# A change to a kernel

A Trainium2 kernel in raw Bass. Each change is traced through the code before it is run; then its result is given, and at the end why.

## The inputs

From the reference program:

~~~python
kernel_name = 'mk_flamingo_gated_d1_seqx_r4_0bcec6'
~~~

The reference program's inputs, by name, type and shape:

~~~text
x: float32 [2, 512, 1024]
ctx_4096: float32 [2, 1024, 1024]
g_xattn: float32 [1]
g_ffn: float32 [1]
L0_xattn_x1_scale: float32 [1]
L0_xattn_x1_zp: float32 [1]
L0_xattn_x2_scale: float32 [1]
L0_xattn_x2_zp: float32 [1]
L0_ffn_W_base: float32 [1024, 1024]
L0_ffn_b_base: float32 [1024]
L0_ffn_W_gate: float32 [8, 1024]
L0_ffn_W_thr: float32 [1024]
L0_ffn_b_thr: float32 [1]
L0_ffn_A_w: float32 [8, 16, 1024]
L0_ffn_B_w: float32 [8, 1024, 16]
~~~

## The kernel

This version passes the check below. Parts that the changes do not touch are left out, as marked.

~~~python
from contextlib import ExitStack
import concourse.bass as bass
from concourse import mybir
F32 = mybir.dt.float32
F32R = mybir.dt.float32r
BF16 = mybir.dt.bfloat16
FP16 = mybir.dt.float16
ALU = mybir.AluOpType
ACT = mybir.ActivationFunctionType
AX = mybir.AxisListType
P = 128
ROUND = 12582912.0
# ... lines 13 to 17 left out
def gated_block(nc, x, ctx_in, g_x, g_f, x1_scale, x1_zp, x2_scale, x2_zp,
                W_base, b_base, W_gate, W_thr, b_thr, A_w, B_w, out):
    B, S, D = x.shape
    O = W_base.shape[0]
    E, R, _ = A_w.shape
    assert E * R == P and O == D
    KT = D // P
    MT = S // P
    T = B * MT
    H = 512
    NH = D // H
    KH = KT // NH
    CPH = KT // 2
    CPB = NH * CPH
    G = P + E + 1
    GP = G + G % 2
    WC = GP + O
    NP = 3
    step = -(-WC // (2 * NP)) * 2
    piece = [(i * step, min((i + 1) * step, WC)) for i in range(NP)]
    outp = [(max(GP - a, 0), max(a - GP, 0), b - max(a, GP)) for a, b in piece]
    NS = 6
    NW = 3
    A1_AFTER = 3
    WH = O // P // NH
    chunks = [("ctx", c) for c in range(CPB)] + [("A", 0), ("gates", 0)]
    chunks += [("W", o) for o in range(O // P)] + [("B", 0)]
# ... lines 45 to 61 stand in the diff
    flip_no = {key: n for n, key in enumerate(flips)}
    flip_bank_of, before_in_bank, last_in_bank = {}, {}, {}
    for n, key in enumerate(flips):
# ... lines 65 to 73 stand in the diff
    copies = [k for k in flips if k[0] == "q1"]
    reads = [k for k in flips if k[0] != "q1"]
    split_keys = [k for k in reads if k[0] not in ("rows", "cols")]
    copy_no = {key: n for n, key in enumerate(copies)}
    read_no = {key: n for n, key in enumerate(reads)}
    split_no = {key: n for n, key in enumerate(split_keys)}
    works = [("q", t) for t in range(MT)] + [("n", 0), ("n", 1), ("q", MT), ("q", MT + 1), ("n", 2)]
    works += [("q", MT + 2), ("q", MT + 3)] + [("n", t) for t in range(3, T)]
    work_no = {key: n for n, key in enumerate(works)}
    es = ExitStack()
    with es:
        def sb(name, shape, dt=F32):
            return es.enter_context(nc.sbuf_tensor(name, shape, dt))
        def sem(name):
            return es.enter_context(nc.semaphore(name))
        xs = sb("xs", [P, T, D])
        q2 = sb("q2", [P, KT, D], BF16)
        ring = sb("ring", [P, NS, 2 * H])
        work = sb("work", [P, NW, D])
        q1 = sb("q1", [P, 2, D], BF16)
        q1T = sb("q1T", [P, KT, S], BF16)
        WTh = sb("WTh", [P, KT, WC], F32R)
        WTl = sb("WTl", [P, KT, WC], F32R)
        BTh = sb("BTh", [P, O], F32R)
        BTl = sb("BTl", [P, O], F32R)
        lnTh = sb("lnTh", [P, 2, D], F32R)
        lnTl = sb("lnTl", [P, 2, D], F32R)
        hw = sb("hw", [P, P])
        hwTh = sb("hwTh", [P, P], F32R)
        hwTl = sb("hwTl", [P, P], F32R)
        colbc = sb("colbc", [P, D])
# ... lines 105 to 111 stand in the diff
        prm = sb("prm", [P, 8])
        con = sb("con", [P, 16])
        st = sb("st", [P, 2, T, 2, 6])
        mv = sb("mv", [P, 2, T, 2])
        cf = sb("cf", [P, 2, T, 5])
        rt = sb("rt", [P, T])
        gt = sb("gt", [P, 2, 64])
        bank = [es.enter_context(nc.psum_tensor(f"bank{i}", [P, H], F32)) for i in range(8)]
        S1, Z1, S2, Z2, GX, GF, BT_ = [prm[:, i:i + 1] for i in range(7)]
        (R1, R2, TGX, TGF, SS, CA, D1, D1C, RROW, BROW, NBT, Z1D, D2) = [con[:, i:i + 1] for i in range(13)]
        s_scales = sem("s_scales")
        s_param = sem("s_param")
        s_recip = sem("s_recip")
        s_bias = sem("s_bias")
        x_loaded = [sem(f"x_loaded{t}") for t in range(T)]
        slot_loaded = [sem(f"slot_loaded{s}") for s in range(NS)]
        s_ident = sem("s_ident")
        pool_step = sem("pool_step")
        dve_step = sem("dve_step")
        act_step = sem("act_step")
        s_tanh = sem("s_tanh")
        s_const = sem("s_const")
        moments = [sem("ln1_moments"), sem("ln2_moments")]
        coefs = [sem("ln1_coefs"), sem("ln2_coefs")]
        q1_affine = sem("q1_affine")
        q1_ready = sem("q1_ready")
        ctx_affine = sem("ctx_affine")
        q2_ready = sem("q2_ready")
        flipped = sem("flipped")
        flip_hi = sem("flip_hi")
        col_added = sem("col_added")
        flip_read = sem("flip_read")
# ... lines 144 to 150 stand in the diff
        max_ready = sem("max_ready")
        exp_ready = sem("exp_ready")
        hw_ready = sem("hw_ready")
        b_regrouped = sem("b_regrouped")
        base_part = sem("base_part")
        xb_ready = sem("xb_ready")
        out_part = sem("out_part")
        gates_loaded = sem("gates_loaded")
        s_stored = sem("s_stored")
        block = es.enter_context(nc.Block())
        def source(key):
            kind, n = key
            dst = ring[:, slot_of[key], :]
            if kind == "ctx":
                b, h, k2 = n // CPB, n % CPB // CPH, n % CPH
                src = ctx_in[b, 2 * k2 * P:2 * (k2 + 1) * P, h * H:(h + 1) * H].rearrange("(k p) n -> p k n", p=P)
                return dst.rearrange("p (k n) -> p k n", k=2), src
            if kind == "A":
                return dst, A_w.rearrange("e r d -> (e r) d")
            if kind == "W":
                return dst, W_base[n * P:(n + 1) * P, :]
            if kind == "B":
# ... lines 173 to 175 left out
        def _(sp):
            def load_x(t):
                b, m = t // MT, t % MT
                sp.dma_start(xs[:, t, :], x[b, m * P:(m + 1) * P, :]).then_inc(x_loaded[t], 16)
            def load(n):
                key = chunks[n]
                if n >= NS:
                    old = chunks[n - NS]
                    if old[0] == "ctx":
                        sp.wait_ge(q2_ready, old[1] + 1)
                    elif old[0] == "B":
                        sp.wait_ge(b_regrouped, 1)
                    else:
                        last = (old[0], old[1], 0 if old[0] == "gates" else 1)
                        sp.wait_ge(flipped, flip_no[last] + 1)
                s = slot_of[key]
                if key[0] == "gates":
# ... lines 193 to 203 left out
            n_first = len(chunks) - CPB
            for n in range(n_first):
                if n == CPB:
                    sp.dma_start(tb[:, :], b_base.rearrange("(a d) -> a d", a=1).to_broadcast([P, O])).then_inc(s_bias, 16)
                load(n)
            for t in range(MT, T):
# ... lines 210 to 212 left out
            for t in range(T):
                b, m = t // MT, t % MT
                if t < T - 1:
                    sp.wait_ge(out_part, NP * (t + 1))
                    sp.dma_start(out[b, m * P:(m + 1) * P, :], xs[:, t, :]).then_inc(s_stored, 16)
                else:
                    for i, (_, c, n) in enumerate(outp):
                        sp.wait_ge(out_part, NP * t + i + 1)
                        sp.dma_start(out[b, m * P:(m + 1) * P, c:c + n], xs[:, t, c:c + n]).then_inc(s_stored, 16)
            sp.wait_ge(s_stored, 16 * (T - 1 + NP))
        def arrived(eng, key):
            eng.wait_ge(slot_loaded[slot_of[key]], 16 * turn_of[key])
        def split_views(key):
            kind, n, i = key
            src = bank[flip_bank_of[key]]
            if kind == "hw":
                return src[:, 0:P], hwTh[:, :], hwTl[:, :]
            if kind == "ln":
                j = n % 2
                cols = slice(i * H, (i + 1) * H)
                return src[:, :], lnTh[:, j, cols], lnTl[:, j, cols]
            if kind == "B":
                v = [t_[:, :].rearrange("k (p j) -> k j p", j=8)[:, 4 * i:4 * i + 4, :] for t_ in (BTh, BTl)]
                return src[:, :].rearrange("k (j p) -> k j p", j=4), v[0], v[1]
            if kind == "gates":
                s = src[:, 0:KT * 16].rearrange("p (k c) -> p k c", k=KT)[:, :, 0:E + 1]
                return s, WTh[:, :, P:G], WTl[:, :, P:G]
            c0 = 0 if kind == "A" else GP + n * P
            s = src[:, :].rearrange("p (k c) -> p k c", k=KH)
            return s, WTh[:, i * KH:(i + 1) * KH, c0:c0 + P], WTl[:, i * KH:(i + 1) * KH, c0:c0 + P]
        def prod_bank(h, m):
            return ((3, 4, 5, 0), (3, 4, 1, 2))[h][m]
        @block.gpsimd
        def _(pool):
            n_step = [0]
            def link(ins):
                n_step[0] += 1
                ins.then_inc(pool_step, 1)
# ... lines 251 to 255 left out
            nc.gpsimd.memset(ones_b[:, :], 1.0).then_inc(s_ident, 1)
            nc.gpsimd.memset(ones_h[:, :], 1.0).then_inc(s_ident, 1)
# ... lines 258 to 261 left out
            def ln_coefs(i, t):
                pool.wait_ge(moments[i], t + 1)
                mean, var = mv[:, i, t, 0:1], mv[:, i, t, 1:2]
                ve, y, c, scale, bias = [cf[:, i, t, n:n + 1] for n in range(5)]
                link(nc.gpsimd.tensor_scalar(ve, var, EPS, None, ALU.add))
                link(nc.gpsimd.tensor_tensor(scale if i else y, ve, mhalf[:, :], ALU.pow))
                if i == 0:
                    link(nc.gpsimd.tensor_tensor(scale, y, R1, ALU.mult))
                    link(nc.gpsimd.tensor_tensor(c, mean, scale, ALU.mult))
                    nc.gpsimd.tensor_tensor(bias, Z1, c, ALU.subtract).then_inc(coefs[i], 1)
                else:
                    link(nc.gpsimd.tensor_tensor(c, mean, scale, ALU.mult))
                    nc.gpsimd.tensor_scalar(bias, c, -1.0, None, ALU.mult).then_inc(coefs[i], 1)
            n_add = [0]
            def sum_k(c):
                b, h, k2 = c // CPB, c % CPB // CPH, c % CPH
# ... lines 278 to 285 stand in the diff
                    for tile in tiles:
# ... lines 287 to 306 stand in the diff
            pool.wait_ge(s_scales, 4 * 16)
# ... lines 308 to 326 stand in the diff
                act.dma_start(prm[:, 2 * i + 1:2 * i + 2], p.rearrange("(a d) -> a d", a=1).to_broadcast([P, 1])
                              ).then_inc(s_scales, 16)
            for i, p in enumerate((g_x, g_f, b_thr)):
                act.dma_start(prm[:, 4 + i:5 + i], p.rearrange("(a d) -> a d", a=1).to_broadcast([P, 1])
                              ).then_inc(s_param, 16)
            def work_free(key):
                n = work_no[key]
                if n >= NW:
                    kind, t = works[n - NW]
                    if kind == "q":
                        act.wait_ge(q1_ready, t + 1)
                    else:
                        act.wait_ge(flipped, flip_no["ln", t, 1] + 1)
                return work[:, n % NW, :]
            def affine_q1(t):
                w = work_free(("q", t))
                act.wait_ge(coefs[0], t + 1)
                nc.scalar.activation(w, xs[:, t, :], ACT.Identity, bias=cf[:, 0, t, 4:5],
                                     scale=cf[:, 0, t, 3:4]).then_inc(q1_affine, 1)
            def affine_ctx(c):
                arrived(act, ("ctx", c))
                s = ring[:, slot_of["ctx", c], :]
                nc.scalar.activation(s, s, ACT.Identity, bias=Z2, scale=R2).then_inc(ctx_affine, 1)
            def add_row_term(t):
                if t % MT == 0:
                    act.wait_ge(flip_read, read_no["rows", t // MT] + 1)
                act.wait_ge(ln_ready, t + 1)
                nc.scalar.activation(xs[:, t, :], xs[:, t, :], ACT.Identity, bias=rt[:, t:t + 1],
                                     scale=1.0).then_inc(row_added, 1)
            def copy_q1T(t):
                m = t % MT
                act.wait_ge(flipped, flip_no["q1", t] + 1)
                if t >= MT and m == 0:
                    act.wait_ge(prod_ready, NH * MT)
                nc.scalar.copy(q1T[:, :, m * P:(m + 1) * P],
                               bank[flip_bank_of["q1", t]][:, :].bitcast(BF16).rearrange("p (k c) -> p k c", k=KT)
                               ).then_inc(q1T_copied, 1)
            def split_hi(key):
                act.wait_ge(flipped, flip_no[key] + 1)
                if key[0] == "ln" and key[1] >= 2:
                    act.wait_ge(base_part, NP * (key[1] - 1))
                if key[0] == "hw" and key[1]:
                    act.wait_ge(base_part, NP * key[1])
                src, hi, _ = split_views(key)
                nc.scalar.copy(hi, src).then_inc(flip_hi, 1)
            def normalise(t):
                w = work_free(("n", t))
                act.wait_ge(coefs[1], t + 1)
                nc.scalar.activation(w, xs[:, t, :], ACT.Identity, bias=cf[:, 1, t, 4:5],
                                     scale=cf[:, 1, t, 3:4]).then_inc(ln_ready, 1)
            def gate_exps(t):
                j = t % 2
                g = bank[3 * j]
                act.wait_ge(g_ready, t + 1)
                act.wait_ge(max_ready, t + 1)
                nc.scalar.activation(gt[:, j, 2:3], g[:, G - 1:G], ACT.Exp, bias=NBT, scale=-1.0).then_inc(exp_ready, 1)
                nc.scalar.activation(gt[:, j, 8:8 + E], g[:, P:P + E], ACT.Exp, bias=gt[:, j, 1:2],
# ... lines 384 to 394 stand in the diff
            nc.scalar.activation(TGF, GF, ACT.Tanh).then_inc(s_tanh, 1)
# ... lines 396 to 428 stand in the diff
                    affine_q1(MT)
                    affine_q1(MT + 1)
                if t + 2 == A1_AFTER:
                    for c in range(CPB, CPB + 2):
                        affine_ctx(c)
                    copy_q1T(MT)
# ... lines 435 to 444 stand in the diff
            n_step = [0]
            def link(ins):
                n_step[0] += 1
                ins.then_inc(dve_step, 1)
                dve.wait_ge(dve_step, n_step[0])
            def ln_moments(i, t):
                if i == 0:
                    dve.wait_ge(x_loaded[t], 16)
# ... lines 453 to 459 stand in the diff
                dve.wait_ge(dve_step, n_step[0])
                nc.vector.bn_aggr(mv[:, i, t, :], st[:, i, t, :, :].rearrange("p a b -> p (a b)")).then_inc(moments[i], 1)
            def round_q1(t):
                dve.wait_ge(q1_affine, t + 1)
                w = work[:, work_no["q", t] % NW, :]
                link(nc.vector.tensor_scalar(w, w, QMAX, 0.0, ALU.min, ALU.max))
                if t >= 2:
                    dve.wait_ge(flipped, flip_no["q1", t - 2] + 1)
                nc.vector.tensor_scalar(q1[:, t % 2, :], w, ROUND, ROUND + CENTRE,
                                        ALU.add, ALU.subtract).then_inc(q1_ready, 1)
            def round_ctx(c):
                b, h, k2 = c // CPB, c % CPB // CPH, c % CPH
                dve.wait_ge(ctx_affine, c + 1)
# ... lines 473 to 479 stand in the diff
                                        ROUND, ROUND + CENTRE, ALU.add, ALU.subtract).then_inc(q2_ready, 1)
            def row_term(b):
                dve.wait_ge(flipped, flip_no["rows", b] + 1)
                nc.vector.tensor_scalar(rt[:, b * MT:(b + 1) * MT], bank[flip_bank_of["rows", b]][:, 0:MT], RROW, BROW,
# ... lines 484 to 502 stand in the diff
                nc.vector.tensor_tensor(lo, src, hi.bitcast(F32), ALU.subtract).then_inc(flip_read, 1)
            def gate_max(t):
                j = t % 2
                dve.wait_ge(g_ready, t + 1)
                link(nc.vector.tensor_reduce(gt[:, j, 0:1], bank[3 * j][:, P:P + E], AX.X, ALU.max))
                nc.vector.tensor_scalar(gt[:, j, 1:2], gt[:, j, 0:1], -1.0, None, ALU.mult).then_inc(max_ready, 1)
            def gate_weights(t):
                j = t % 2
                g = gt[:, j, :]
                dve.wait_ge(exp_ready, 2 * (t + 1))
                link(nc.vector.tensor_scalar(g[:, 3:4], g[:, 2:3], 1.0, None, ALU.add))
                link(nc.vector.reciprocal(g[:, 5:7], g[:, 3:5]))
                link(nc.vector.tensor_scalar(g[:, 7:8], g[:, 5:6], MAX_THRESHOLD, None, ALU.mult))
                link(nc.vector.tensor_scalar(g[:, 16:16 + E], g[:, 8:8 + E], g[:, 6:7], g[:, 7:8],
                                             ALU.mult, ALU.subtract))
                link(nc.vector.tensor_scalar(g[:, 24:24 + E], g[:, 16:16 + E], 0.0, 0.0, ALU.max, ALU.add,
                                             accum_out=g[:, 32:33]))
                link(nc.vector.tensor_scalar(g[:, 33:34], g[:, 32:33], 0.0, g[:, 32:33], ALU.is_equal, ALU.add))
                link(nc.vector.reciprocal(g[:, 34:35], g[:, 33:34]))
                link(nc.vector.tensor_scalar(g[:, 40:40 + E], g[:, 24:24 + E], g[:, 34:35], SCALING,
                                             ALU.mult, ALU.mult))
                if t:
                    dve.wait_ge(flipped, flip_no["hw", t - 1, 0] + 1)
                nc.vector.tensor_tensor(hw[:, :].rearrange("p (e r) -> p e r", e=E),
                                        bank[3 * j][:, 0:P].rearrange("p (e r) -> p e r", e=E),
                                        g[:, 40:40 + E].unsqueeze(2).to_broadcast([P, E, R]),
                                        ALU.mult).then_inc(hw_ready, 1)
            def finish(t):
                j = t % 2
                dve.wait_ge(xb_ready, t + 1)
                for i, (a, c, n) in enumerate(outp):
                    dve.wait_ge(base_part, NP * t + i + 1)
                    part = xs[:, t, c:c + n]
                    nc.vector.scalar_tensor_tensor(out=part, in0=bank[3 * j + i][:, a:a + n], scalar=TGF, in1=part,
                                                   op0=ALU.mult, op1=ALU.add).then_inc(out_part, 1)
            ln_moments(0, 0)
            dve.wait_ge(s_scales, 4 * 16)
            nc.vector.reciprocal(R1, S1).then_inc(s_recip, 1)
            nc.vector.reciprocal(R2, S2).then_inc(s_recip, 1)
            for t in range(1, MT):
                ln_moments(0, t)
            for t in range(MT):
                round_q1(t)
            round_ctx(0)
            round_ctx(1)
            round_ctx(2)
# ... lines 549 to 559 stand in the diff
            link(nc.vector.tensor_tensor(D1C, CA, D1, ALU.mult))
            link(nc.vector.tensor_tensor(RROW, CA, D2, ALU.mult))
            link(nc.vector.tensor_tensor(Z1D, RROW, D1, ALU.mult))
# ... lines 563 to 595 stand in the diff
                    for m in range(MT, T):
                        ln_moments(0, m)
                if t + 2 == A1_AFTER:
                    round_q1(MT)
                    round_q1(MT + 1)
                    for c in range(CPB, CPB + 2):
# ... lines 602 to 618 stand in the diff
            def flip_bank(key):
                old = before_in_bank[key]
                if old and old in copy_no:
                    pe.wait_ge(q1T_copied, copy_no[old] + 1)
                elif old:
                    pe.wait_ge(flip_read, read_no[old] + 1)
                return bank[flip_bank_of[key]]
            def flip_q1(t):
                pe.wait_ge(q1_ready, t + 1)
                pb = flip_bank(("q1", t))[:, :].bitcast(BF16)
                for k in range(KT):
                    ins = nc.tensor.transpose(pb[:, k * P:(k + 1) * P], q1[:, t % 2, k * P:(k + 1) * P], idb[:, :])
                ins.then_inc(flipped, 1)
            def row_sums(b):
                pe.wait_ge(q1T_copied, (b + 1) * MT)
                pb = flip_bank(("rows", b))
                for m in range(MT):
                    for k in range(KT):
# ... lines 637 to 663 stand in the diff
                elif key[0] == "B":
                    flip_B(key[2])
                else:
                    flip_weights(*key)
            def flip_weights(kind, n, i):
                pb = flip_bank((kind, n, i))
                s = ring[:, slot_of[kind, n], :]
                if i == 0:
                    arrived(pe, (kind, n))
                for k in range(KH):
                    ins = nc.tensor.transpose(pb[:, k * P:(k + 1) * P], s[:, (i * KH + k) * P:(i * KH + k + 1) * P],
                                              idf[:, :])
                ins.then_inc(flipped, 1)
            def flip_gates():
                arrived(pe, ("gates", 0))
                pe.wait_ge(gates_loaded, 16)
                pb = flip_bank(("gates", 0, 0))
                for k in range(KT):
                    ins = nc.tensor.transpose(pb[:, k * 16:k * 16 + E + 1],
                                              ring[0:E + 1, slot_of["gates", 0], k * P:(k + 1) * P],
                                              idf[0:E + 1, 0:E + 1])
                ins.then_inc(flipped, 1)
            def flip_B(i):
                pb = flip_bank(("B", 0, i))
                pe.wait_ge(b_regrouped, 1)
                for j in range(4):
                    ins = nc.tensor.transpose(pb[:, j * P:(j + 1) * P], colbc[:, (4 * i + j) * P:(4 * i + j + 1) * P],
                                              idf[:, :])
                ins.then_inc(flipped, 1)
            def flip_ln(t):
                pe.wait_ge(ln_ready, t + 1)
                s = work[:, work_no["n", t] % NW, :]
                for i in range(NH):
                    pb = flip_bank(("ln", t, i))
                    for k in range(KH):
# ... lines 699 to 713 stand in the diff
                pe.wait_ge(hw_ready, t + 1)
                pb = flip_bank(("hw", t, 0))
                nc.tensor.transpose(pb[:, 0:P], hw[:, :], idf[:, :]).then_inc(flipped, 1)
            def moe(t):
                j = t % 2
                pe.wait_ge(flip_read, read_no["hw", t, 0] + 1)
                hi, lo = hwTh[:, :], hwTl[:, :]
                for i, (a, c, n) in enumerate(outp):
                    o = bank[3 * j + i][:, a:a + n]
                    mm(o, hi, BTh[:, c:c + n], start=False, stop=False, skip_group_check=True)
                    mm(o, hi, BTl[:, c:c + n], start=False, stop=False, skip_group_check=True)
                    mm(o, lo, BTh[:, c:c + n], start=False, stop=True, skip_group_check=True).then_inc(base_part, 1)
# ... lines 726 to 770 stand in the diff
                    flip_q1(MT + 1)
                moe(t)
_INS = ['x', 'ctx_4096', 'g_xattn', 'g_ffn', 'L0_xattn_x1_scale', 'L0_xattn_x1_zp', 'L0_xattn_x2_scale',
        'L0_xattn_x2_zp', 'L0_ffn_W_base', 'L0_ffn_b_base', 'L0_ffn_W_gate', 'L0_ffn_W_thr', 'L0_ffn_b_thr',
        'L0_ffn_A_w', 'L0_ffn_B_w']
def kernel(**inputs):
    import numpy as _np
    import concourse.bacc as _bacc
    from concourse import mybir as _mybir
    from concourse.bass_utils import run_bass_kernel_spmd as _run
    nc = _bacc.Bacc("TRN2", target_bir_lowering=False, num_devices=1)
    arrays, args = {}, []
# ... lines 783 to 791 left out
~~~

## The check

Each version is built for the chip and then run in the instruction-level simulator with its race detector on. The run must end, and the outputs must be finite and agree with the reference within bounds. A version can fail by a data race, a semaphore race, a deadlock, NaN or inf, wrong values, a read of memory that it has not written, or a refusal by the build. The simulator fills memory that was never written with NaN and refuses most reads of bytes that still belong to an earlier tile.

## Change 1, to the kernel above

~~~diff
--- before.py
+++ after.py
@@ -45,17 +45,25 @@
     chunks += [("ctx", c) for c in range(CPB, B * CPB)]
     slot_of = {key: n % NS for n, key in enumerate(chunks)}
     turn_of = {key: n // NS + 1 for n, key in enumerate(chunks)}
-    flips = [("q1", t) for t in range(MT)] + [("rows", 0), ("cols", 0, 0)]
-    early = [("A", 0, 0), ("A", 0, 1), ("gates", 0, 0)] + [("W", o, i) for o in range(WH) for i in range(NH)]
-    late = [("W", o, i) for o in range(WH, O // P) for i in range(NH)] + [("B", 0, 0), ("B", 0, 1)]
-    flips += early + [("cols", 0, 1)] + late[:6] + [("ln", 0, 0), ("ln", 0, 1)] + late[6:]
+    early = [("A", 0, 0), ("A", 0, 1), ("gates", 0, 0)] + [("W", o, i) for o in range(2) for i in range(NH)]
+    late = [("W", o, i) for o in range(2, O // P) for i in range(NH)] + [("B", 0, 0), ("B", 0, 1)]
+    flips = [("q1", t) for t in range(MT)] + [("rows", 0), ("cols", 0, 0), ("cols", 0, 1)] + early
+    flips += late[:4] + [("ln", 0, 0), ("ln", 0, 1)] + late[4:6]
     for t in range(T):
         if t == A1_AFTER:
-            flips += [("rows", 1), ("cols", 1, 0), ("cols", 1, 1)]
+            flips += [("rows", 1), ("cols", 1, 1)]
+        if t == 0:
+            flips += late[6:10]
+        if t + 1 == A1_AFTER:
+            flips += [("cols", 1, 0)]
+        if t + 1 < T and t + 1 != MT:
+            flips += [("ln", t + 1, 0), ("ln", t + 1, 1)]
+        if t == 0:
+            flips += late[10:]
         if t + 1 == A1_AFTER:
             flips += [("q1", MT + 2), ("q1", MT + 3)]
         flips += [("hw", t, 0)]
-        if t + 1 < T:
+        if t + 1 == MT:
             flips += [("ln", t + 1, 0), ("ln", t + 1, 1)]
         if t + 2 == A1_AFTER:
             flips += [("q1", MT), ("q1", MT + 1)]
@@ -65,9 +73,9 @@
         if key in early:
             i = (7, 5, 0)[early.index(key) % 3]
         elif key in late:
-            i = (5, 6, 7, 0, 5, 6, 7, 5, 6, 7)[late.index(key)]
+            i = (5, 0, 7, 5, 3, 4, 5, 3, 4, 5, 3, 4, 5, 3)[late.index(key)]
         else:
-            i = 6 + sum(k not in early and k not in late for k in flips[:n]) % 2
+            i = 6 + (sum(k not in early and k not in late for k in flips[:n]) + (n > 4)) % 2
         flip_bank_of[key] = i
         before_in_bank[key] = last_in_bank.get(i)
         last_in_bank[i] = key
@@ -105,7 +113,7 @@
         tb = sb("tb", [P, O])
         idf = sb("idf", [P, P])
         idb = sb("idb", [P, P], BF16)
-        ones_b = sb("ones_b", [P, 2], BF16)
+        ones_b = sb("ones_b", [P, P], BF16)
         ones_h = sb("ones_h", [P, P], FP16)
         colacc = sb("colacc", [P, H], FP16)
         mhalf = sb("mhalf", [P, 1])
@@ -144,7 +152,7 @@
         q1T_copied = sem("q1T_copied")
         prod_ready = sem("prod_ready")
         x1_part = sem("x1_part")
-        x1_ready = sem("x1_ready")
+        cols_added = sem("cols_added")
         row_added = sem("row_added")
         ln_ready = sem("ln_ready")
         g_ready = sem("g_ready")
@@ -278,8 +286,8 @@
                 pool.wait_ge(q2_ready, c + 1)
                 tiles = [q2[:, 2 * k2 + i, h * H:(h + 1) * H] for i in range(2)]
                 if k2 == 0:
-                    if c:
-                        pool.wait_ge(flipped, flip_no["cols", (c - 1) // CPB, (c - 1) % CPB // CPH] + 1)
+                    if h:
+                        pool.wait_ge(flipped, flip_no["cols", b, h - 1] + 1)
                     nc.gpsimd.tensor_tensor(colacc[:, :], tiles[0], tiles[1], ALU.add).then_inc(col_added, 1)
                     n_add[0] += 1
                 else:
@@ -287,20 +295,12 @@
                         pool.wait_ge(col_added, n_add[0])
                         nc.gpsimd.tensor_tensor(colacc[:, :], colacc[:, :], tile, ALU.add).then_inc(col_added, 1)
                         n_add[0] += 1
-            def add_columns(b, h, m):
-                if m == 0:
-                    pool.wait_ge(flip_read, read_no["cols", b, h] + 1)
-                pool.wait_ge(x1_part, (b * NH + h) * MT + m + 1)
-                part = xs[:, b * MT + m, h * H:(h + 1) * H]
-                nc.gpsimd.tensor_tensor(part, part, colbc[:, h * H:(h + 1) * H], ALU.add).then_inc(x1_ready, 1)
-            def after_product(b):
+            def add_columns(b, h):
+                pool.wait_ge(flip_read, read_no["cols", b, h] + 1)
+                pool.wait_ge(q1_affine, (b + 1) * MT)
                 for m in range(MT):
-                    add_columns(b, 0, m)
-                for m in range(MT):
-                    add_columns(b, 1, m)
-                    if m:
-                        ln_coefs(1, b * MT + m - 1)
-                ln_coefs(1, b * MT + MT - 1)
+                    part = xs[:, b * MT + m, h * H:(h + 1) * H]
+                    nc.gpsimd.tensor_tensor(part, part, colbc[:, h * H:(h + 1) * H], ALU.add).then_inc(cols_added, 1)
             def add_bias(t):
                 pool.wait_ge(row_added, t + 1)
                 nc.gpsimd.tensor_tensor(xs[:, t, :], xs[:, t, :], tb[:, :], ALU.add).then_inc(xb_ready, 1)
@@ -308,19 +308,27 @@
             pool.wait_ge(s_recip, 1)
             for m in range(MT):
                 ln_coefs(0, m)
-            for c in range(CPB):
-                sum_k(c)
-            after_product(0)
+            add_columns(0, 0)
+            add_columns(0, 1)
+            for m in range(MT):
+                ln_coefs(1, m)
             pool.wait_ge(s_const, 2)
             for t in range(T):
                 if t == 0:
                     for m in range(MT, T):
                         ln_coefs(0, m)
                 if t == A1_AFTER:
-                    for c in range(CPB, 2 * CPB):
+                    add_columns(1, 1)
+                    for m in range(MT, T):
+                        ln_coefs(1, m)
+                add_bias(t)
+                if t + 2 == A1_AFTER:
+                    for c in range(CPB, CPB + CPH):
                         sum_k(c)
-                    after_product(1)
-                add_bias(t)
+                if t + 1 == A1_AFTER:
+                    add_columns(1, 0)
+                    for c in range(CPB + CPH, 2 * CPB):
+                        sum_k(c)
         @block.scalar
         def _(act):
             for i, p in enumerate((x1_zp, x2_zp)):
@@ -384,11 +392,14 @@
                                      accum_out=gt[:, j, 4:5]).then_inc(exp_ready, 1)
             for t in range(MT):
                 affine_q1(t)
+            copy_q1T(0)
+            copy_q1T(1)
             act.wait_ge(s_recip, 2)
-            for c in range(CPH):
-                affine_ctx(c)
-                copy_q1T(c)
-            for c in range(CPH, CPB):
+            affine_ctx(0)
+            copy_q1T(2)
+            affine_ctx(1)
+            copy_q1T(3)
+            for c in range(2, CPB):
                 affine_ctx(c)
             act.wait_ge(s_param, 3 * 16)
             nc.scalar.activation(TGX, GX, ACT.Tanh).then_inc(s_tanh, 1)
@@ -396,33 +407,36 @@
             for key in early + late[:4]:
                 split_hi(key)
             normalise(0)
+            split_hi(("ln", 0, 0))
+            split_hi(("ln", 0, 1))
             split_hi(late[4])
             split_hi(late[5])
             act.wait_ge(s_const, 2)
-            split_hi(("ln", 0, 0))
-            split_hi(("ln", 0, 1))
             for t in range(T):
                 if t + 1 < T and t + 1 != MT:
                     normalise(t + 1)
                 if t == 0:
-                    for key in late[6:8]:
+                    for key in late[6:10]:
                         split_hi(key)
                     arrived(act, ("B", 0))
-                    act.wait_ge(x1_ready, NH * MT)
+                    act.wait_ge(cols_added, NH * MT)
                     nc.scalar.copy(colbc[:, :].rearrange("p (j e r) -> p e j r", j=8, e=E),
                                    ring[:, slot_of["B", 0], :].rearrange("p (e j r) -> p e j r", e=E, j=8)
                                    ).then_inc(b_regrouped, 1)
-                    split_hi(late[8])
-                    split_hi(late[9])
                 gate_exps(t)
                 add_row_term(t)
+                if t + 1 < T and t + 1 != MT:
+                    split_hi(("ln", t + 1, 0))
+                    split_hi(("ln", t + 1, 1))
+                if t == 0:
+                    for key in late[10:]:
+                        split_hi(key)
                 if t + 1 == A1_AFTER:
                     copy_q1T(MT + 2)
                     copy_q1T(MT + 3)
                 split_hi(("hw", t, 0))
                 if t + 1 == MT:
                     normalise(t + 1)
-                if t + 1 < T:
                     split_hi(("ln", t + 1, 0))
                     split_hi(("ln", t + 1, 1))
                 if t + 3 == A1_AFTER:
@@ -435,10 +449,10 @@
                     affine_q1(MT + 2)
                     copy_q1T(MT + 1)
                     affine_q1(MT + 3)
-                    for c in range(CPB + 2, CPB + 5):
+                    for c in range(CPB + 2, CPB + 4):
                         affine_ctx(c)
                 if t + 1 == A1_AFTER:
-                    for c in range(CPB + 5, 2 * CPB):
+                    for c in range(CPB + 4, 2 * CPB):
                         affine_ctx(c)
         @block.vector
         def _(dve):
@@ -453,7 +467,7 @@
                 for h in range(NH):
                     if i == 1:
                         b, m = t // MT, t % MT
-                        dve.wait_ge(x1_ready, (b * NH + h) * MT + m + 1)
+                        dve.wait_ge(x1_part, (b * NH + h) * MT + m + 1)
                     ins = nc.vector.bn_stats(st[:, i, t, h, :], xs[:, t, h * H:(h + 1) * H])
                     ins.then_inc(dve_step, 1)
                     n_step[0] += 1
@@ -473,7 +487,6 @@
                 s = ring[:, slot_of["ctx", c], :]
                 link(nc.vector.tensor_scalar(s, s, QMAX, 0.0, ALU.min, ALU.max))
                 if b:
-                    dve.wait_ge(col_added, (h + 1) * (KT - 1))
                     dve.wait_ge(prod_ready, (h + 1) * MT)
                 nc.vector.tensor_scalar(q2[:, 2 * k2:2 * k2 + 2, h * H:(h + 1) * H],
                                         s.rearrange("p (k n) -> p k n", k=2),
@@ -484,19 +497,15 @@
                                         ALU.mult, ALU.add).then_inc(flip_read, 1)
             def col_term(b, h):
                 dve.wait_ge(flipped, flip_no["cols", b, h] + 1)
-                if b:
-                    dve.wait_ge(x1_ready, (h + 1) * MT)
                 nc.vector.tensor_scalar(colbc[:, h * H:(h + 1) * H], bank[flip_bank_of["cols", b, h]][:, :], D1C, None,
                                         ALU.mult).then_inc(flip_read, 1)
-            def add_product(b, h, col_term):
-                for m in range(MT):
-                    if m == 2:
-                        col_term(b, h)
-                    n = (b * NH + h) * MT + m
-                    dve.wait_ge(prod_ready, n + 1)
-                    part = xs[:, b * MT + m, h * H:(h + 1) * H]
-                    nc.vector.scalar_tensor_tensor(out=part, in0=bank[prod_bank(h, m)][:, :], scalar=CA, in1=part,
-                                                   op0=ALU.mult, op1=ALU.add).then_inc(x1_part, 1)
+            def add_product(b, h, m):
+                n = (b * NH + h) * MT + m
+                dve.wait_ge(prod_ready, n + 1)
+                dve.wait_ge(cols_added, n + 1)
+                part = xs[:, b * MT + m, h * H:(h + 1) * H]
+                nc.vector.scalar_tensor_tensor(out=part, in0=bank[prod_bank(h, m)][:, :], scalar=CA, in1=part,
+                                               op0=ALU.mult, op1=ALU.add).then_inc(x1_part, 1)
             def split_lo(key):
                 dve.wait_ge(flip_hi, split_no[key] + 1)
                 src, hi, lo = split_views(key)
@@ -549,11 +558,8 @@
             link(nc.vector.tensor_scalar(D1, Z1, -1.0, CENTRE, ALU.mult, ALU.add))
             link(nc.vector.tensor_scalar(D2, Z2, -1.0, CENTRE, ALU.mult, ALU.add))
             link(nc.vector.tensor_tensor(SS, S1, S2, ALU.mult))
-            round_ctx(3)
-            round_ctx(4)
-            round_ctx(5)
-            round_ctx(6)
-            round_ctx(7)
+            for c in range(3, CPB):
+                round_ctx(c)
             dve.wait_ge(s_param, 3 * 16)
             dve.wait_ge(s_tanh, 2)
             link(nc.vector.tensor_tensor(CA, SS, TGX, ALU.mult))
@@ -563,33 +569,42 @@
             link(nc.vector.tensor_scalar(BROW, Z1D, float(D), None, ALU.mult))
             link(nc.vector.tensor_scalar(NBT, BT_, -1.0, None, ALU.mult))
             row_term(0)
-            add_product(0, 0, col_term)
+            col_term(0, 0)
+            add_product(0, 0, 0)
+            add_product(0, 0, 1)
+            col_term(0, 1)
+            add_product(0, 0, 2)
+            add_product(0, 0, 3)
             for key in early:
                 split_lo(key)
-            add_product(0, 1, col_term)
-            split_lo(late[0])
-            split_lo(late[1])
+            add_product(0, 1, 0)
             ln_moments(1, 0)
-            split_lo(late[2])
-            split_lo(late[3])
+            for m in range(1, MT):
+                add_product(0, 1, m)
+            for key in late[:4]:
+                split_lo(key)
+            split_lo(("ln", 0, 0))
+            split_lo(("ln", 0, 1))
+            split_lo(late[4])
+            split_lo(late[5])
             dve.wait_ge(s_bias, 16)
             nc.vector.tensor_scalar(tb[:, :], tb[:, :], TGF, None, ALU.mult).then_inc(s_const, 2)
-            split_lo(late[4])
-            split_lo(late[5])
             ln_moments(1, 1)
-            split_lo(("ln", 0, 0))
-            split_lo(("ln", 0, 1))
-            for key in late[6:]:
+            for key in late[6:10]:
                 split_lo(key)
             ln_moments(1, 2)
             ln_moments(1, 3)
             for t in range(T):
-                if t and t != A1_AFTER:
-                    finish(t - 1)
                 gate_max(t)
                 gate_weights(t)
+                if t + 1 < T and t + 1 != MT:
+                    split_lo(("ln", t + 1, 0))
+                    split_lo(("ln", t + 1, 1))
+                if t == 0:
+                    for key in late[10:]:
+                        split_lo(key)
                 split_lo(("hw", t, 0))
-                if t + 1 < T:
+                if t + 1 == MT:
                     split_lo(("ln", t + 1, 0))
                     split_lo(("ln", t + 1, 1))
                 if t + 3 == A1_AFTER:
@@ -602,17 +617,21 @@
                         round_ctx(c)
                     round_q1(MT + 2)
                     round_q1(MT + 3)
-                    round_ctx(CPB + 2)
+                    for c in range(CPB + 2, CPB + 4):
+                        round_ctx(c)
                 if t + 1 == A1_AFTER:
-                    for c in range(CPB + 3, CPB + 8):
+                    col_term(1, 0)
+                    for c in range(CPB + 4, CPB + 8):
                         round_ctx(c)
-                    finish(t)
+                finish(t)
+                if t + 1 == A1_AFTER:
                     row_term(1)
-                    for h in range(NH):
-                        add_product(1, h, col_term)
-                    for m in range(MT, T):
-                        ln_moments(1, m)
-            finish(T - 1)
+                    col_term(1, 1)
+                    for m in range(MT):
+                        add_product(1, 0, m)
+                    for m in range(MT):
+                        add_product(1, 1, m)
+                        ln_moments(1, MT + m)
         @block.tensor
         def _(pe):
             mm = nc.tensor.matmul
@@ -637,27 +656,31 @@
                         ins = mm(pb[:, m:m + 1], q1T[:, k, m * P:(m + 1) * P], ones_b[:, 0:1],
                                  start=(k == 0), stop=(k == KT - 1))
                 ins.then_inc(flipped, 1)
-            def product(b, h, weights=()):
-                weights = list(weights)
-                for k in range(KT):
-                    if k % 2 == 0:
-                        pe.wait_ge(q2_ready, (b * NH + h) * CPH + k // 2 + 1)
-                    if weights and k == 2:
-                        pe.wait_ge(x1_part, MT)
-                    if weights and k >= 2:
-                        for _ in range(2):
-                            if weights:
-                                flip_weight(weights.pop(0))
-                    for m in ((2, 3, 0, 1) if h and k == 0 else range(MT)):
-                        if k == 0 and h == 1 and m < 2:
+            def product(b, h, after_chunk):
+                for k2 in range(CPH):
+                    pe.wait_ge(q2_ready, (b * NH + h) * CPH + k2 + 1)
+                    for m in ((2, 3, 0, 1) if h and k2 == 0 else range(MT)):
+                        if b == h == k2 == 0:
+                            pe.wait_ge(q1T_copied, m + 1)
+                        if k2 == 0 and h == 1 and m < 2:
                             pe.wait_ge(x1_part, b * NH * MT + m + 1)
-                        ins = mm(bank[prod_bank(h, m)][:, :], q1T[:, k, m * P:(m + 1) * P],
-                                 q2[:, k, h * H:(h + 1) * H], start=(k == 0), stop=(k == KT - 1))
+                        for k in (2 * k2, 2 * k2 + 1):
+                            ins = mm(bank[prod_bank(h, m)][:, :], q1T[:, k, m * P:(m + 1) * P],
+                                     q2[:, k, h * H:(h + 1) * H], start=(k == 0), stop=(k == KT - 1))
                         if k == KT - 1:
                             ins.then_inc(prod_ready, 1)
+                    if k2 in after_chunk:
+                        after_chunk[k2]()
             def column_sums(b, h):
-                pe.wait_ge(col_added, (b * NH + h + 1) * (KT - 1))
-                mm(flip_bank(("cols", b, h))[:, :], ones_h[:, :], colacc[:, :], start=True, stop=True).then_inc(flipped, 1)
+                pb = flip_bank(("cols", b, h))
+                if b == 0:
+                    pe.wait_ge(q2_ready, (b * NH + h + 1) * CPH)
+                    for k in range(KT):
+                        ins = mm(pb[:, :], ones_b[:, :], q2[:, k, h * H:(h + 1) * H], start=(k == 0), stop=(k == KT - 1))
+                else:
+                    pe.wait_ge(col_added, (h + 1) * (KT - 1))
+                    ins = mm(pb[:, :], ones_h[:, :], colacc[:, :], start=True, stop=True)
+                ins.then_inc(flipped, 1)
             def flip_weight(key):
                 if key[0] == "gates":
                     flip_gates()
@@ -699,15 +722,18 @@
                         ins = nc.tensor.transpose(pb[:, k * P:(k + 1) * P],
                                                   s[:, (i * KH + k) * P:(i * KH + k + 1) * P], idf[:, :])
                     ins.then_inc(flipped, 1)
-            def combined(t, i):
+            def combined(t, i, weights=()):
                 j = t % 2
                 a, b = piece[i]
                 o = bank[3 * j + i][:, 0:b - a]
+                weights = list(weights)
                 for k in range(KT):
                     hi, lo = lnTh[:, j, k * P:(k + 1) * P], lnTl[:, j, k * P:(k + 1) * P]
                     mm(o, hi, WTh[:, k, a:b], start=(k == 0), stop=False, skip_group_check=True)
                     mm(o, hi, WTl[:, k, a:b], start=False, stop=False, skip_group_check=True)
                     ins = mm(o, lo, WTh[:, k, a:b], start=False, stop=(k == KT - 1), skip_group_check=True)
+                    if weights and k:
+                        flip_weight(weights.pop(0))
                 if i == 0:
                     ins.then_inc(g_ready, 1)
             def flip_hw(t):
@@ -726,45 +752,48 @@
             pe.wait_ge(s_ident, 3 + 2 * (GP > G))
             for t in range(MT):
                 flip_q1(t)
-            row_sums(0)
-            product(0, 0)
+            def flip_early(a, b):
+                pe.wait_ge(x1_part, MT)
+                for key in early[a:b]:
+                    flip_weight(key)
+            product(0, 0, {0: lambda: row_sums(0)})
             column_sums(0, 0)
-            pe.wait_ge(x1_part, 2)
-            product(0, 1, early)
-            column_sums(0, 1)
-            for key in late[:6]:
+            product(0, 1, {0: lambda: column_sums(0, 1), 1: lambda: flip_early(0, 3), 2: lambda: flip_early(3, 7)})
+            for key in late[:4]:
                 flip_weight(key)
             flip_ln(0)
-            for key in late[6:]:
+            pe.wait_ge(x1_part, NH * MT)
+            for key in late[4:6]:
                 flip_weight(key)
-            pe.wait_ge(flip_read, read_no[late[3]] + 1)
+            pe.wait_ge(flip_read, read_no[late[1]] + 1)
             for t in range(T):
                 if t == A1_AFTER:
-                    row_sums(1)
-                    pe.wait_ge(out_part, NP * (t - 1))
                     pe.wait_ge(out_part, NP * (t - 1) + 1)
-                    product(1, 0)
-                    column_sums(1, 0)
+                    product(1, 0, {0: lambda: row_sums(1), 1: lambda: column_sums(1, 1)})
                     pe.wait_ge(out_part, NP * t)
-                    product(1, 1)
-                    column_sums(1, 1)
-                    pe.wait_ge(x1_part, 2 * NH * MT)
+                    product(1, 1, {})
+                    pe.wait_ge(x1_part, 2 * NH * MT - 2)
                 if t >= 2:
                     pe.wait_ge(out_part, NP * (t - 1))
                 if t == 1:
                     pe.wait_ge(flip_read, read_no[late[-1]] + 1)
                 pe.wait_ge(flip_read, read_no["ln", t, 1] + 1)
-                combined(t, 0)
+                combined(t, 0, late[6:10] if t == 0 else ())
+                if t + 1 == A1_AFTER:
+                    column_sums(1, 0)
+                if t + 1 < T and t + 1 != MT:
+                    flip_ln(t + 1)
                 if t == 0:
-                    pe.wait_ge(flip_read, read_no[late[-1]] + 1)
-                    pe.wait_ge(x1_part, NH * MT)
-                combined(t, 1)
+                    pe.wait_ge(flip_read, read_no[late[5]] + 1)
+                combined(t, 1, late[10:] if t == 0 else ())
                 if t + 1 == A1_AFTER:
                     flip_q1(MT + 2)
                     flip_q1(MT + 3)
                 flip_hw(t)
-                if t + 1 < T:
+                if t + 1 == MT:
                     flip_ln(t + 1)
+                if t == 0:
+                    pe.wait_ge(flip_read, read_no[late[-3]] + 1)
                 combined(t, 2)
                 if t + 2 == A1_AFTER:
                     flip_q1(MT)
~~~

### Trace

**Step 1. Hunks in order.**
- Flip list: `late` starts at o=2 (14 keys). Both batch-0 `cols` come before `early`, and `("cols",1,0)` comes before the t=2 `ln` keys.
- Banks: a new `late` tuple of 14, and the 6/7 alternation shifted by `n > 4`.
- `ones_b` is widened to [P, P]; semaphore `x1_ready` is replaced by `cols_added`.
- Pool: `sum_k` only for b=1; `add_columns` adds into `xs` before the product.
- Pool loop: `add_columns(1,0)` after `add_bias(2)`, `add_columns(1,1)` at t=3.
- ACT: prologue order, `late[6:10]`/`late[10:]`, `ln` splits moved before `hw`.
- DVE: `ln_moments` waits `x1_part`; `round_ctx` loses its `col_added` wait; `add_product` waits `cols_added`; the loop is reordered, with `col_term(1,0)` late in t=2.
- PE: `product` by chunk with callbacks; batch-0 `column_sums` from `q2` through `ones_b`; `combined` interleaves weight flips; the loop is reordered.

**Step 2. Sizes.** The sizes used are D=O=1024 and S=512, with E=8 and R=16, consistent with the drawn constants (`range(3, CPB)` replaces 3 to 7, so CPB=8). Then KT=8, MT=4, T=8, CPH=4, GP=138, WC=1162 and step=388. The pieces are 0–388, 388–776 and 776–1162.

**Step 3. Does PE issue flips in list order?** The list is q1 0–3, rows0, cols00, cols01, early(7), late[:4], ln0, late[4:6], late[6:10], ln1, late[10:], hw0, then ln2, hw1, q1 4, q1 5, cols10, ln3, q1 6, q1 7, hw2, rows1, cols11, hw3, ln4. On PE, `product(0,0)` calls rows0. `product(0,1)` calls cols01, early 0–2 and early 3–6. `combined(0,0, late[6:10])` pops one key at each of k=1..4. At t=2 the order is `column_sums(1, 0)`, `flip_ln(3)`, `flip_q1(6)`, `flip_q1(7)`, `flip_hw(2)`. The orders agree, so counts on `flipped` name the right flips.

**Step 4. Are the weights ready for each piece at t=0?** Piece 0 ends at column 388, which is W column 249, so o=0,1, all in `early`. Piece 1 ends at W column 637, so o up to 4, meaning late[5], and `read_no[late[5]] + 1` is waited. Piece 2 needs o=7, late[11], which is `late[-3]`, also waited. Each count covers its data.

**Step 5. Do the new flip banks meet product banks?** Early flips use 7, 5 and 0; product(0,0) holds 3, 4, 5, 0, and `flip_early` waits `x1_part, MT`. late[4] takes bank 3, which product(0,1) used, after `pe.wait_ge(x1_part, NH * MT)`. Bank 0 held late[1] before `combined(0,0)`, and that read is waited. Bank 3 last held late[13], and t=1 waits `late[-1]`. These close.

**Step 6. Can b=1 rounding overwrite `q2` while `column_sums(0, 0)` still reads it?** `prod_ready` reaches 4 before that matmul group. DVE, however, passed `col_term(0, 0)`, which waits for the cols00 flip, long before `round_ctx(8)` at t=1. That wait closes it. The group's operands are BF16 and its output fills one 512-wide fp32 bank. `ones_b` is filled by `memset(ones_b[:, :], 1.0)`, counted in `s_ident`.

**Step 7. Is `xs` written by Pool while still read?** `add_columns` waits `q1_affine, (b + 1) * MT`, and that affine follows the moments through `coefs`. `add_product` then waits `cols_added, n + 1`. Batch 0 is ordered.

**Step 8. Does DVE read flips in `read_no` order?** Every wait on `flip_read` is a bare count, so the order matters. Reads before cols10 are rows0, cols00, cols01 (3), early (10), late (24), ln0, ln1, ln2 (30), hw0, hw1 (32). Hence `read_no` is cols10=32, ln(3,0)=33, ln(3,1)=34, hw2=35.

DVE through t=1 follows that order: row_term, two col_terms, early, late[:4], ln0, late[4:6], late[6:10], ln1, late[10:], hw0, ln2, hw1. The count stands at 32.

At t=2 DVE runs `gate_max(2)`, `gate_weights(2)`, `split_lo(("ln", 3, 0))`, `split_lo(("ln", 3, 1))`, `split_lo(("hw", 2, 0))`, and only then `col_term(1, 0)`. So the actual increments are ln(3,0)→33, ln(3,1)→34, hw2→35, cols10→36. List and engine disagree.

**Step 9. What do the PE waits at t=2 make of this?** Banks come from 6 + (index+1)%2, with the index counted among keys outside early and late. cols10 is index 17, bank 6; ln(3,0) 18, bank 7; ln(3,1) 19, bank 6; q1 6 is 20, bank 7; q1 7 is 21, bank 6; hw2 is 22, bank 7.

- `flip_bank(ln(3,0))`: the predecessor in bank 7 is q1 5, guarded by `q1T_copied`. ACT copies it at t=1, so this passes.
- `flip_bank(ln(3,1))`: the predecessor in bank 6 is cols10, so `flip_read >= 33`. DVE's read of ln(3,0) supplies 33 and it passes, although cols10 is still unread. Its sums in bank 6 are overwritten.
- `flip_q1(6)`: the predecessor is ln(3,0), so `flip_read >= 34`, met by ln(3,1).
- `flip_q1(7)`: the predecessor is ln(3,1), so `flip_read >= 35`. DVE stands at 34.

**Step 10. Can DVE reach 35?** Its next flip read is `split_lo(("hw", 2, 0))`, which waits `flip_hi` for hw2. On ACT, `split_hi(("hw", 2, 0))` stands behind `copy_q1T(MT + 3)`, which waits for q1 7 to be flipped. It also needs hw2 itself flipped, and PE issues `flip_hw(2)` after `flip_q1(7)`. PE waits for DVE, DVE for ACT, ACT for PE. Nothing but DVE increments `flip_read`, and its t=2 body is printed in full. The ring closes on every schedule.

**Step 11. Could another failure come first?** The early overwrite of bank 6 would race with `col_term(1, 0)`, but that instruction stands behind hw2 in DVE's queue and never runs. Pool's `add_columns(1, 0)` waits for 33, so it may pass early and add stale `colbc`. DVE's write to `colbc` likewise never comes, so no second access meets it. The t=0 and t=1 waits reach t=2: `column_sums(1, 0)` needs `col_added` 7, from `sum_k(8..11)` after `round_ctx(8..11)`, all in t=1.

**Step 12. Weighing.** The out-of-order `flip_read` at t=2 makes two waits pass too soon and one impossible. The impossible one, `flip_q1(7)` needing 35 while hw2's read lies behind it, is certain and keeps the racing readers from running. The forecast is a hang.

Verdict before the run: it deadlocks (chance of passing: 3 in 100).

### Result

The version deadlocked.

~~~text
DeadlockException: Deadlock detected!
simulate(): machine quiescent with 25 timeline(s) still parked — deadlock:
  core 0 I-117: parked on SemWait { wait: SyncWait { sync_type: semaphore, id: 149, ant_name: Some("out_part"), wait_mode: sem_ge_imm, wait_value: Some(9), wait_reg: None }, receive_overhead_ns: 0 }
  core 0 I-1851: parked on SemWait { wait: SyncWait { sync_type: semaphore, id: 135, ant_name: Some("flip_read"), wait_mode: sem_ge_imm, wait_value: Some(35), wait_reg: None }, receive_overhead_ns: 29 }
  core 0 I-305: parked on SemWait { wait: SyncWait { sync_type: semaphore, id: 131, ant_name: Some("q2_ready"), wait_mode: sem_ge_imm, wait_value: Some(13), wait_reg: None }, receive_overhead_ns: 8 }
[cut]
~~~

## Trying a fix

Step 8 found this fault: DVE reads `("cols", 1, 0)` last although `read_no` gives it 32. `flip_read` >= 35 is step 9's `flip_q1(7)` wait. `q2_ready` >= 13 fits Pool's `sum_k(12)`, `out_part` >= 9 likely the t=2 store. The message is cut. DVE must read it first.

~~~diff
--- before.py
+++ after.py
@@ -598,4 +598,6 @@
                 gate_max(t)
                 gate_weights(t)
+                if t + 1 == A1_AFTER:
+                    col_term(1, 0)
                 if t + 1 < T and t + 1 != MT:
                     split_lo(("ln", t + 1, 0))
@@ -621,5 +623,4 @@
                         round_ctx(c)
                 if t + 1 == A1_AFTER:
-                    col_term(1, 0)
                     for c in range(CPB + 4, CPB + 8):
                         round_ctx(c)
~~~

DVE now reads cols10, both ln 3 halves and hw2 as 33 to 36, so 35 comes before PE needs it. The earlier `col_term(1, 0)` waits only for `column_sums(1, 0)`, fed by t=1 rounding and Pool sums. Its `colbc` half was last read by the B flips at t=0. Batch 1 never ran; `product(1, 0)` has no direct `q1T_copied` wait and relies on the hw2 chain, the main remaining risk. Chance of passing: 85 in 100.

The patched version passed the check.

The run confirms the order of reads, with nothing run on a chip. The patch cures the fault, giving up only the column read's place behind the `ln` 3 and hw2 splits. The cause's "must read it first" holds while list and PE keep their order; "last" means of those four reads, since `row_term(1)` follows. The forecast's "Batch 1 never ran" is false: its first roundings had run, not its products.

## Why change 1 failed

A wait on `flip_read` is a bare count, so it covers a flip only if DVE's read of that flip is among the first that many reads. Reading in the order of `flips` ensures that. The rule comes from the code. Before the change the batch-1 column flips stood at t=3 behind `("rows", 1)`, and DVE ran `row_term(1)` and the two `add_product` calls in that order. The ring consists of program order and semaphore counts, so a chip would hang as well (not run).

The trace in hindsight. Steps 8 to 10 decided it. The recount gives the same numbers: 3 + 7 + 14 + 6 + 2 = 32 reads before cols10, with banks 6 and 7 as stated.

Step 2 took E=8 and R=16, as the input list gives them, and the piece columns of step 4 rest on that. Step 11's "may pass early" for `add_columns(1, 0)` is likely settled: Pool parked in `sum_k(12)` stands after it. If so, step 12 is wrong that the racing readers were kept from running: `col_term(1, 0)` was, but Pool's read of `colbc` was not. That early pass and the overwrite of unread sums in bank 6 are gone from the patched version, where the count of 33 is the column read.

To carry over. When a change reorders flips and their readers under one counting semaphore, list the reading engine's increments in program order beside the table that numbers them. At the first mismatch, look for a wait that passes early and one whose increment lies behind the waiter.
